# A change to a kernel

A Trainium2 kernel in raw Bass. Each change is traced through the code before it is run; then its result is given, and at the end why.

## The inputs

The reference program's inputs, by name, type and shape:

~~~text
L0_attn_x: float32 [16, 256, 128]
L0_attn_W: float32 [128, 384]
L0_ffn_router_w: float32 [8, 128]
L0_ffn_rg: float32 [8, 128, 512]
L0_ffn_ru: float32 [8, 128, 512]
L0_ffn_rd: float32 [8, 512, 128]
L0_ffn_sg: float32 [128, 1024]
L0_ffn_su: float32 [128, 1024]
L0_ffn_sd: float32 [1024, 128]
L1_attn_in_proj_weight: float32 [384, 128]
L1_attn_in_proj_bias: float32 [384]
L1_attn_out_proj_weight: float32 [128, 128]
L1_attn_out_proj_bias: float32 [128]
L1_ffn_w_red: float32 [128, 16]
L1_ffn_wg: float32 [8, 16]
L1_ffn_w1: float32 [8, 128, 512]
L1_ffn_b1: float32 [8, 512]
L1_ffn_w2: float32 [8, 512, 128]
L1_ffn_b2: float32 [8, 128]
~~~

## The kernel

This version passes the check below. Parts that the changes do not touch are left out, as marked.

~~~python
from contextlib import ExitStack
import numpy as np
import concourse.bass as bass
import concourse.mybir as mybir
F32 = mybir.dt.float32
BF16 = mybir.dt.bfloat16
I32 = mybir.dt.int32
U32 = mybir.dt.uint32
ALU = mybir.AluOpType
ACT = mybir.ActivationFunctionType
AX = mybir.AxisListType.X
P = 128
BATCH, SEQ, D = 16, 256, 128
T = BATCH * SEQ
NT = T // P
QT = SEQ // P
LN_EPS = 1e-5
NEG = -9e15
E0, I0, IS0 = 8, 512, 1024
CAP = 5 * T // 4 // E0
CT = CAP // P
SLOTS = E0 * CAP
HALF = CAP // 2
# ... lines 24 to 29 stand in the diff
MAX_BIAS = 8.0
PARTS = 3
TILE = 32
HG = P // TILE
KROWS = PARTS * PARTS * HD
LIN = KROWS
MROW = LIN + 2 * PARTS
KALL = MROW + PARTS
# ... lines 38 to 43 stand in the diff
E1, I1, GD = 8, 512, 16
TILES = NT + E1 - 1
ROW = D + 4
XR = 8
PART_TILES = 4
STATS_PARTS = NT // PART_TILES
ID_ROW = D + 1
NO_TOKEN = 1 << 20
W_ALL = 2 * I1 + I1 // P + D
EXP_LAG = 25
# ... lines 54 to 59 stand in the diff
TURN_OUT, COPY_OUT, OUT = BACK + 7, BACK + 9, BACK + 12
RESIDUAL, RESIDUAL_STATS, RESIDUAL_VARIANCE, ROOT_5 = BACK + 13, BACK + 14, BACK + 15, BACK + 16
NORM_5_0, NORM_5_1, TURN_5, COPY_5, ROUTER_5, LOGITS_5 = BACK + 18, BACK + 24, BACK + 27, BACK + 28, BACK + 31, BACK + 32
# ... lines 63 to 66 left out
QUADS = NT // QUAD
def bf16_parts(value):
    parts, rest = [], np.float32(value)
    for _ in range(PARTS):
# ... lines 71 to 94 left out
def alive(b, n):
    return not isinstance(b, int) or 0 <= b < n
def pipelined(eng, step, n, lag, peel=2, places=2, ahead=0):
    for b in range(peel):
        step(b, b % places)
    with eng.Fori(peel // places, (n - ahead) // places) as i:
        for k in range(places):
            step(places * i + k, k)
    for b in range(n - ahead, n + lag):
        step(b, b % places)
# ... lines 105 to 108 left out
def _build(nc, t, ctx):
# ... lines 110 to 113 left out
    bank = [ctx.enter_context(nc.psum_tensor(f"bank{n}", [P, 512], F32)) for n in range(8)]
    xw = sb("xw", [P, NT, ROW])
# ... lines 116 to 149 left out
    half = sb("half", [P, E1])
    tile_no = sb("tile_no", [P, TILES, E1])
    empty_row = sb("empty_row", [P, ROW])
    slot5 = sb("slot5", [P, NT, 1], U32)
    lg5 = sb("lg5", [P, NT, E1])
# ... lines 155 to 163 left out
    slope_row = sb("slope_row", [1, PARTS * NH])
    slope_col = sb("slope_col", [PARTS * NH, 1])
    ARENA = 36900
    arena = sb("arena", [P, ARENA])
    used = [0]
    def carve(shape, dt=F32):
        n = int(np.prod(shape[1:])) * (2 if dt == BF16 else 4) // 4
        a = arena[:, used[0]:used[0] + n]
        used[0] += n
        assert used[0] <= ARENA, used
        if dt != F32:
            a = a.bitcast(dt)
        if len(shape) > 2:
            names = "abcde"[:len(shape) - 1]
            a = a.rearrange(f"p ({' '.join(names)}) -> p {' '.join(names)}",
                            **{n: m for n, m in zip(names[1:], shape[2:])})
        return a
    hidden = carve([P, 2, IS0 // P, GT * P])
    after_hidden, used[0] = used[0], 0
# ... lines 183 to 196 left out
    rinv = carve([P, 2, QT])
    probsT = carve([P, QT, SEQ])
# ... lines 199 to 210 stand in the diff
    xg = carve([P, 2, CT, ID_ROW])
    xgT = carve([P, 2, CAP])
    eo = carve([P, 2, CT, D])
    r_rms = carve([P, NT])
    rk = [carve([P, NT, 2]) for _ in range(4)]
    send_rows = carve([P, 4, 2, ID_ROW])
    send_slot = sb("send_slot", [P, 4, 2], U32)
    after_routed = used[0]
# ... lines 219 to 224 stand in the diff
    norm3 = carve([P, 2, QT, 2])
    h3 = carve([P, 2, QT, D])
# ... lines 227 to 247 stand in the diff
    q_row = carve([P, SEQ], BF16)
    k_row = carve([P, SEQ], BF16)
    one_row = carve([P, SEQ], BF16)
    slope_rows = carve([P, SEQ], BF16)
    used[0] = after_routed
# ... lines 253 to 255 left out
    used[0] = 0
# ... lines 257 to 307 left out
    sent = [sem(f"sent{k}") for k in range(4)]
    gu_mm = sem("gu_mm")
    sil_done = sem("sil_done")
    hid_done = sem("hid_done")
    down_mm = sem("down_mm")
    down_read = sem("down_read")
# ... lines 314 to 323 left out
    back_rows_done = sem("back_rows_done")
# ... lines 325 to 341 left out
    qk3_in = [sem(f"qk3_in{k}") for k in range(RING)]
# ... lines 343 to 345 left out
    rows_set = sem("rows_set")
    factor_set = sem("factor_set")
    factored = sem("factored")
    rows_in = sem("rows_in")
# ... lines 350 to 403 left out
    part_dram = nc.dram_tensor("qk_parts", (2, 2, PARTS, P, SEQ), BF16).ap()
    def wait_apart(eng, *waits):
        for s, v in waits:
            eng.wait_ge(s, v)
            eng.sem_inc(waits_met, 1)
# ... lines 409 to 414 left out
    def _(sp):
        sp.dma_start(wqkv[:], t["L0_attn_W"]).then_inc(w_in, 16)
        for c in range(XC):
            n = NT // XC
            sp.dma_start(x[:, n * c:n * c + n, :], x_dram[:, n * c:n * c + n, :]).then_inc(x_in[c], 16)
        for dst, src in ((w3[:], t["w3"]), (w_out[:], t["w_out"]), (bqk[:], t["bqk"]),
                         (bv[:], t["bv"]), (bo[:], t["bo"].partition_broadcast(P))):
            sp.dma_start(dst, src).then_inc(w3_in, 16)
        sp.dma_start(w_router, t["L0_ffn_router_w"]).then_inc(w_shared_in, 16)
        sp.dma_start(w_sg, t["L0_ffn_sg"]).then_inc(w_shared_in, 16)
        sp.dma_start(w_su, t["L0_ffn_su"]).then_inc(w_shared_in, 16)
        sp.dma_start(w_sd, t["L0_ffn_sd"].rearrange("(c p) d -> p c d", p=P)).then_inc(w_shared_in, 16)
        for dst, src in ((w_redT[:], t["w_redT"]), (wgT[:], t["wgT"]), (wg_all[:], t["wg"].partition_broadcast(P))):
            sp.dma_start(dst, src).then_inc(w3_in, 16)
# ... lines 429 to 434 left out
                     empty_row[:].unsqueeze(1).to_broadcast([P, E1 * T // P, ROW])).then_inc(tables_in, 16)
        sp.wait_ge(slope_set, 2)
# ... lines 437 to 443 stand in the diff
        def load_expert(e, p):
            if alive(e, E0):
                if alive(e - 2, E0):
                    sp.wait_ge(xg_tr, e - 1)
                    sp.wait_ge(back_rows_done, e - 1)
# ... lines 449 to 452 left out
        load_weights(1, 1)
        for k in range(4):
# ... lines 455 to 471 stand in the diff
            if c >= 5:
# ... lines 473 to 495 stand in the diff
        sp.wait_ge(tables_in, 16)
        for n, (name, width) in enumerate((("w1", I1), ("w2", I1), ("b1", I1 // P))):
            at = (0, I1, 2 * I1)[n]
            sp.dma_start(w_all[:, :, at:at + width], t[name]).then_inc(tables_in, 16)
# ... lines 500 to 506 left out
        sp.wait_ge(sent5, 16 * NT)
        pipelined(sp, sorted_rows, TILES, 0, XR, XR, XR - 1)
# ... lines 509 to 511 left out
    def _(pool):
# ... lines 513 to 520 left out
        def rsqrt(n):
            lo = PART_TILES * (n % STATS_PARTS)
            r4 = rstd[:, lo:lo + PART_TILES]
            pool.wait_ge(var_done, n + 1)
            nc.gpsimd.tensor_scalar(r4, mean_var[:, lo:lo + PART_TILES, 1], LN_EPS, None, ALU.add).then_inc(eps_done, 1)
# ... lines 526 to 532 left out
        nc.gpsimd.iota(iota_e[:], pattern=[[0, NT], [1, E0]], base=0, channel_multiplier=0,
                       allow_small_or_imprecise_dtypes=True)
        nc.gpsimd.iota(back_id[:], pattern=[[2 * P, NT], [1, 2]], base=0, channel_multiplier=2,
                       allow_small_or_imprecise_dtypes=True)
        nc.gpsimd.iota(spare_slot[:], pattern=[[2 * P, NT], [1, 2]], base=SLOTS, channel_multiplier=2,
# ... lines 538 to 545 left out
        nc.gpsimd.memset(half[:], 0.5)
# ... lines 547 to 570 left out
        nc.gpsimd.tensor_tensor(inv_norm[:], inv_norm[:], half[:], ALU.pow).then_inc(norm_root, 1)
        def send(i):
            for k in range(4):
                if not isinstance(i, int):
                    pool.wait_ge(sent[k], 32 * i)
# ... lines 576 to 579 left out
            for k in range(4):
                for j in range(2):
                    nc.gpsimd.indirect_dma_start(out=xg_dram, out_offset=bass.IndirectOffsetOnAxis(ap=send_slot[:, k, j:j + 1], axis=0),
                                                 in_=send_rows[:, k, j, :], in_offset=None).then_inc(sent[k], 16)
# ... lines 584 to 586 left out
        with pool.Fori(1, NT // 4) as i:
# ... lines 588 to 593 left out
        def bias_strips():
            pool.wait_ge(slope_in, 16)
            strip(nc.gpsimd.iota(rel, pattern=[[1, SEQ + P]], base=-P, channel_multiplier=-1, allow_small_or_imprecise_dtypes=True))
            for h in range(FULL):
# ... lines 598 to 600 left out
                if n == PARTS:
# ... lines 602 to 604 left out
            for h in range(FULL, CLAMPED):
                f = factor[:, h - FULL, :]
                strip(nc.gpsimd.tensor_scalar(f, rel[:, P:P + SEQ], -SLOPES[h], MAX_BIAS, ALU.mult, ALU.add))
                strip(nc.gpsimd.tensor_scalar(f, f, 0.0, None, ALU.min))
            n = PARTS * NH
            strip(nc.gpsimd.memset(one_row[0:n], 1.0))
            strip(nc.gpsimd.iota(rel[0:n, 0:SEQ], pattern=[[1, SEQ]], base=0, channel_multiplier=0, allow_small_or_imprecise_dtypes=True))
            strip(nc.gpsimd.tensor_copy(q_row[0:n], rel[0:n, 0:SEQ]))
# ... lines 613 to 624 stand in the diff
                                             oob_is_err=False).then_inc(eo_out[p], 16)
        places(0)
# ... lines 627 to 632 left out
        def root(mean_var, shift, scale, done):
            nc.gpsimd.tensor_scalar(scale, mean_var[:, :, 1], LN_EPS, None, ALU.add).then_inc(root_step, 1)
# ... lines 635 to 654 left out
        def output_bias(c):
            pool.wait_ge(h3_done, c + 1)
            xs = x[:, QT * c:QT * c + QT, :]
            nc.gpsimd.tensor_tensor(xs, xs, bo[:].unsqueeze(1).to_broadcast([P, QT, D]), ALU.add).then_inc(bo_done, 1)
        def root5(e):
            pool.wait_ge(var5_done, e + 1)
            root(mv5[:, e % 2], xw[:, QT * e:QT * e + QT, D + 2], xw[:, QT * e:QT * e + QT, D + 3], rstd5_done)
        def apply_factor(n):
# ... lines 663 to 666 left out
            for k in range(QT):
                first = capped_from(h, k)
                if first < SEQ:
                    pr = prT3[:, n % PR, k, first:SEQ]
                    last = nc.gpsimd.tensor_tensor(pr, pr, factor[:, h - FULL, first - P * k:SEQ - P * k], ALU.mult)
# ... lines 672 to 680 left out
        def add5(q):
            found = picked_b[:, QUAD * q:QUAD * q + QUAD]
            pool.wait_ge(quad5, 2 * q + 1)
            nc.gpsimd.tensor_tensor(quad_sum[:, 0:2], found[:, 0:2], found[:, 2:4], ALU.add).then_inc(root_step, 1)
            pool.wait_ge(root_step, root_steps[0] + 1)
            nc.gpsimd.tensor_tensor(quad_sum[:, 2], quad_sum[:, 0], quad_sum[:, 1], ALU.add).then_inc(root_step, 1)
            root_steps[0] += 2
            pool.wait_ge(root_step, root_steps[0])
            nc.gpsimd.tensor_tensor(before_b[:], before_b[:], quad_sum[:, 2], ALU.add).then_inc(quad5, 1)
        for slot3 in range(FIRST_SLOT, LAST_SLOT):
# ... lines 691 to 713 left out
    def hidden_e(p):
        return hidden[:, p].rearrange("p c t -> p (c t)")[:, 0:I0 // P * CAP].rearrange("p (c t) -> p c t", t=CAP)
# ... lines 716 to 718 left out
    def _(dve):
        def link(ins):
            chain[0] += 1
            ins.then_inc(dve_chain, 1)
            dve.wait_ge(dve_chain, chain[0])
        def part_stats(k):
            dve.wait_ge(x_in[k * PART_TILES // (NT // XC)], 16)
# ... lines 726 to 735 left out
        def step(b, p):
# ... lines 737 to 746 left out
            if alive(c, BATCH):
# ... lines 748 to 751 left out
                for u in range(QT):
                    nc.vector.scalar_tensor_tensor(out=x[:, 2 * c + u, :], in0=bank[6 + q][:, P * u:P * u + P],
                                                   scalar=rinv[:, q, u:u + 1], in1=x[:, 2 * c + u, :],
                                                   op0=ALU.mult, op1=ALU.add).then_inc(att_done, 1)
# ... lines 756 to 765 left out
            if alive(c, BATCH):
# ... lines 767 to 776 left out
                for u in range(QT):
                    first = P * u
# ... lines 779 to 801 left out
        nc.vector.tensor_scalar(r_rms, ln_tmp[:], RMS_EPS, None, ALU.add).then_inc(ms_done, 1)
        def highest(values, best, lo=0, n=NT):
# ... lines 804 to 807 left out
        def first_of(index, onehot, lo=0, n=NT):
# ... lines 809 to 825 left out
        nc.vector.tensor_reduce(inv_norm[:], wg_all[:], AX, ALU.add).then_inc(sq_done, 1)
        logits, rest, rank = rt[0], rt[1], rt[2]
        weight, mine, fits, goes = rk
        def route_logits():
            dve.wait_ge(router_mm, NG)
# ... lines 831 to 841 left out
        def route_second():
            first_of(rs[2], oh[:, 1])
            nc.vector.tensor_tensor(rs[4], rs[3], rs[1], ALU.subtract).then_inc(d12_done, 1)
            nc.vector.tensor_tensor(picked_b, oh[:, 0], oh[:, 1], ALU.add).then_inc(picked, 1)
        def route_weights():
            dve.wait_ge(e2_done, 1)
            link(nc.vector.tensor_scalar(rs[6], rs[5], 1.0, None, ALU.add))
# ... lines 849 to 851 left out
        def route_rank(k):
            link(nc.vector.tensor_tensor(rt[3], oh[:, k], rank, ALU.mult))
            link(nc.vector.tensor_reduce(mine[:, :, k], rt[3], AX, ALU.add))
        def route_slots():
            link(nc.vector.tensor_scalar(fits, mine, float(CAP), None, ALU.is_lt))
            for k in range(2):
                last = nc.vector.scalar_tensor_tensor(out=goes[:, :, k], in0=rs[2 * k], scalar=float(CAP), in1=mine[:, :, k],
                                                      op0=ALU.mult, op1=ALU.add)
# ... lines 860 to 862 left out
            link(nc.vector.tensor_tensor(goes, goes, spare_slot[:], ALU.add))
# ... lines 864 to 895 left out
        def product(n, k, out, free):
            dve.wait_ge(sil_done, n + 1)
            if free is not None:
                dve.wait_ge(down_mm, free)
# ... lines 900 to 924 stand in the diff
                    nc.vector.tensor_copy(eo[:, p, 4, :], bank[7][:, 0:P]).then_inc(down_read, 1)
# ... lines 926 to 935 stand in the diff
            for u in range(QT):
                last = nc.vector.scalar_tensor_tensor(out=x[:, 2 * c + u, :], in0=given[:, p, 2 * u + k, :],
                                                      scalar=gate_w[:, 2 * c + u, k:k + 1], in1=x[:, 2 * c + u, :],
                                                      op0=ALU.mult, op1=ALU.add)
# ... lines 940 to 953 left out
        def row_max(n):
# ... lines 955 to 962 left out
            for u in range(QT):
                last = nc.vector.tensor_tensor_reduce(biased[n % 2 * QT + u], bank[n % 2][:, SEQ * u:SEQ * u + SEQ],
                                                      alibi[:, h, P * (1 - u):P * (1 - u) + SEQ], -1.0, BIG,
                                                      ALU.add, ALU.min, nmax3[:, c % 2, u, h:h + 1])
# ... lines 967 to 978 left out
        def divide(e, u):
            sums = bank[5][:].rearrange("p (n d) -> p n d", d=TILE)
            dve.wait_ge(ob_tr, QT * e + u + 1)
            nc.vector.reciprocal(rinv3[:, u], sums[:, :, HD]).then_inc(rinv3_done, 1)
# ... lines 983 to 985 left out
            nc.vector.tensor_tensor(o3[:, u].rearrange("p (h d) -> p h d", d=HD), sums[:, :, 0:HD],
                                    rinv3[:, u].unsqueeze(2).to_broadcast([P, NH, HD]), ALU.mult).then_inc(o3_done, 1)
        def residual(e):
            dve.wait_ge(bo_done, e + 1)
            dve.wait_ge(out3_mm, e + 1)
            xs = x[:, QT * e:QT * e + QT, :]
            nc.vector.tensor_tensor(xs, bank[5][:, 0:SEQ].rearrange("p (u d) -> p u d", d=D), xs, ALU.add).then_inc(res3_done, 1)
# ... lines 993 to 1042 left out
        for slot3 in range(FIRST_SLOT, LAST_SLOT):
# ... lines 1044 to 1083 left out
                residual(c)
            if (c := batch_at(slot3, RESIDUAL_STATS)) is not None:
# ... lines 1086 to 1091 stand in the diff
                                            op0=ALU.mult, op1=ALU.add))
        link(nc.vector.tensor_scalar(counts, counts, float(P - 1), None, ALU.add))
# ... lines 1094 to 1096 left out
        link(nc.vector.tensor_tensor_scan(upto, ones_t[:, 0:E1], counts, 0.0, ALU.mult, ALU.add))
        link(nc.vector.tensor_tensor(first, upto, counts, ALU.subtract))
        begun = oh.rearrange("p a t e -> p (a t e)")[:, 0:TILES * E1].rearrange("p (j e) -> p j e", e=E1)
        link(nc.vector.tensor_tensor(begun, tile_no[:], first.unsqueeze(1).to_broadcast([P, TILES, E1]), ALU.is_ge))
        link(nc.vector.tensor_reduce(owner, begun, AX, ALU.add))
        link(nc.vector.memset(upto[:, 0:1], 0.0))
        link(nc.vector.tensor_scalar(upto[:, 1:E1], counts[:, 0:E1 - 1], -1.0, float(T // P), ALU.mult, ALU.add))
        nc.vector.tensor_scalar(tile_expert[:], owner, -1.0, None, ALU.add)
        link(nc.vector.tensor_tensor(begun, begun, upto.unsqueeze(1).to_broadcast([P, TILES, E1]), ALU.mult))
        link(nc.vector.tensor_reduce(owner, begun, AX, ALU.add))
        link(nc.vector.tensor_tensor(owner, owner, tile_no[:, :, 0], ALU.add))
# ... lines 1108 to 1110 left out
        def tile_step(j, p):
            if alive(j, TILES):
# ... lines 1113 to 1115 left out
                nc.vector.tensor_scalar(hj[:, p % 2], xr[:, p, 0:D], xr[:, p, D + 3:D + 4], xr[:, p, D + 2:D + 3],
                                        ALU.mult, ALU.add).then_inc(hj_done, 1)
# ... lines 1118 to 1122 left out
            if alive(c, TILES):
# ... lines 1124 to 1126 left out
                nc.vector.scalar_tensor_tensor(out=rj[:, q2], in0=bank[4 + q2][:, 0:D], scalar=xr[:, r, D:D + 1],
                                               in1=xr[:, r, 0:D], op0=ALU.mult, op1=ALU.add).then_inc(rj_done, 1)
        pipelined(dve, tile_step, TILES, 3, XR, XR, XR - 1)
    @block.scalar
    def _(act):
# ... lines 1132 to 1165 left out
        pipelined(act, step, BATCH, 2, 4)
        def keep_xT(g, p):
            act.wait_ge(tr4_done, g + 1)
            nc.scalar.activation(xfT[:, bass.ds(GT * P * g, GT * P)], bank[p][:], ACT.Copy).then_inc(xfT_done, 1)
        pipelined(act, keep_xT, NG, 0)
        def silu(n, k, width):
            act.wait_ge(gu_mm, n + 1)
            if not isinstance(n, int) or n >= 2:
                act.wait_ge(hid_done, n - 1)
            nc.scalar.activation(sil[:, k, 0:width], bank[2 + k][:, 0:width], ACT.Silu).then_inc(sil_done, 1)
        def shared(g, p):
            for c in range(8):
                silu(8 * g + c, c % 2, GT * P)
# ... lines 1179 to 1196 stand in the diff
            if n >= PR:
                act.wait_ge(pv3_mm, n // HG - PR // HG + 1)
            nc.scalar.activation(prT3[:, n % PR].rearrange("p k t -> p (k t)"), bank[2 + n % 2][:], ACT.Exp).then_inc(exp3_done, 1)
        def keep_group(g):
            act.wait_ge(pv3_mm, g + 1)
            c, k = divmod(g, NH // HG)
            if k == 0 and c >= 1:
                act.wait_ge(ob_tr, QT * c)
            nc.scalar.activation(oTu[:, k, :], bank[4][:, 0:SEQ], ACT.Copy).then_inc(po_copied, 1)
# ... lines 1206 to 1219 left out
        def values(c):
            act.wait_ge(v3_mm, c + 1)
            if c >= VRING:
                act.wait_ge(pv3_mm, NH // HG * (c - VRING + 1))
            for u in range(QT):
                last = nc.scalar.activation(v3[:, c % VRING, u, :, 0:HD],
                                            bank[6][:, SEQ + D * u:SEQ + D * u + D].rearrange("p (h d) -> p h d", d=HD), ACT.Copy)
# ... lines 1227 to 1234 left out
        def copy_max(c):
# ... lines 1236 to 1238 left out
            nc.scalar.activation(max_rows[0:PARTS * NH, c % 2], bank[6][0:PARTS * NH, 0:P].bitcast(BF16), ACT.Copy).then_inc(max_rows_done, 1)
        def send_max(c):
            wait_apart(act, (max_rows_done, c + 1))
            act.dma_start(qs[MROW:KALL, c % RING], max_rows[0:PARTS * NH, c % 2]).then_inc(max_in[c % 2], 16)
        def copy_oT(e):
# ... lines 1244 to 1246 left out
            nc.scalar.activation(oT3, bank[5][:, 0:SEQ], ACT.Copy).then_inc(oT3_done, 1)
        def norm5(e, u):
# ... lines 1249 to 1253 left out
            last = nc.scalar.activation(h5[:, e % 2, u, :], x[:, i, :], ACT.Identity, scale=xw[:, i, D + 3:D + 4],
# ... lines 1255 to 1257 left out
        def turned5(e):
# ... lines 1259 to 1261 left out
            nc.scalar.activation(h5T, bank[7][:, 0:SEQ], ACT.Copy).then_inc(h5T_done, 1)
        def keep_logits(e):
            act.wait_ge(router5_mm, e + 1)
            nc.scalar.activation(lg5[:, QT * e:QT * e + QT, :].rearrange("p t e -> p (t e)"), bank[7][:, SEQ:SEQ + QT * E1], ACT.Copy).then_inc(lg5_done, 1)
        def exp5(q):
# ... lines 1267 to 1273 stand in the diff
            if n is not None:
                exponent(n)
            n = head_at(slot3, KEEP)
            if n is not None and n % HG == HG - 1:
                keep_group(n // HG)
# ... lines 1279 to 1301 left out
                turned5(c)
            if (c := batch_at(slot3, LOGITS_5)) is not None:
# ... lines 1304 to 1309 stand in the diff
                if alive(j - 2, TILES):
                    act.wait_ge(up_mm, j - 1)
# ... lines 1312 to 1321 left out
        pipelined(act, tile_step, TILES, 1, 4, 4, 3)
    @block.tensor
    def _(pe):
# ... lines 1325 to 1381 left out
        pipelined(pe, step, BATCH, 2, 4)
        pe.wait_ge(w_shared_in, 64)
        def turn_rows(g):
# ... lines 1385 to 1387 left out
            for j in range(GT):
                last = nc.tensor.transpose(bank[g % 2][:, P * j:P * j + P], xf[:, GT * g + j, :], ident[:])
            last.then_inc(tr4_done, 1)
        def route(g):
            pe.wait_ge(xfT_done, g + 1)
            for i in range(GT * g, GT * g + GT):
                last = nc.tensor.matmul(bank[6][:, E0 * i:E0 * i + E0], xfT[:, P * i:P * i + P], w_router, start=True, stop=True)
# ... lines 1395 to 1397 left out
        for g in range(NG):
            if g + 1 < NG:
# ... lines 1400 to 1411 left out
        def gate_up(n, k, width, wg, wu, rhs):
            if not isinstance(n, int) or n >= 2:
                pe.wait_ge(hid_done, n - 1)
            nc.tensor.matmul(bank[2 + k][:, 0:width], wg, rhs, start=True, stop=True)
# ... lines 1416 to 1422 stand in the diff
                            xfT[:, bass.ds(512 * g, 512)])
                if isinstance(g, int) and g == 0 and c == 5:
                    pe.wait_ge(picked, 1)
# ... lines 1426 to 1434 stand in the diff
                    for j in range(GT):
                        for f in range(8):
# ... lines 1437 to 1443 stand in the diff
                if alive(s - 1, E0):
                    pe.wait_ge(xgT_done, s)
# ... lines 1446 to 1449 left out
            for k in range(8):
                if alive(e, E0):
                    c, half = k // 2, k % 2
# ... lines 1453 to 1464 stand in the diff
                                                    hidden_e(p)[:, f, P * j:P * j + P], w_ed[:, p, f, :],
# ... lines 1466 to 1471 stand in the diff
            if c >= 1:
                pe.wait_ge(v3_done, c)
# ... lines 1474 to 1496 left out
        def score(n):
            c, h = divmod(n, NH)
# ... lines 1499 to 1505 stand in the diff
            for u in range(QT):
                last = nc.tensor.matmul(bank[n % 2][:, SEQ * u:SEQ * u + SEQ], qs[0:rows, c % RING, h, P * u:P * u + P],
                                        ks[0:rows, c % RING, h, :], start=True, stop=True)
            last.then_inc(s3_mm, 1)
        def turn_max(c):
# ... lines 1511 to 1517 left out
            for u in range(QT):
                last = nc.tensor.transpose(bank[6][0:PARTS * NH, P // 2 * u:P // 2 * u + P // 2].bitcast(BF16),
                                           max_part[:, u].rearrange("p a h -> p (a h)"), ident_b[:])
            last.then_inc(max_tr, 1)
        def score_turned(n):
# ... lines 1523 to 1527 left out
            for k in range(QT):
                out = bank[2 + n % 2][:, SEQ * k:SEQ * k + SEQ]
                biases = range(BIAS_PARTS[h]) if h < FULL else ()
                last = nc.tensor.matmul(out, ks[0:KALL, c % RING, h, P * k:P * k + P], qs[0:KALL, c % RING, h, :],
# ... lines 1532 to 1536 left out
        def weigh(g, u):
            c, k = divmod(g, NH // HG)
            if u == 0:
                pe.wait_ge(exp3_done, HG * (g + 1))
                if k * HG < CLAMPED:
                    pe.wait_ge(factored, factors_to(HG * g + HG - 1))
                if k == 0:
# ... lines 1544 to 1549 stand in the diff
            if u == QT - 1:
                last.then_inc(pv3_mm, 1)
        def turn_back(e, u):
            pe.wait_ge(po_copied, NH // HG * (e + 1))
# ... lines 1554 to 1557 left out
            for g in range(NH // HG):
                last = nc.tensor.transpose(bank[5][:, P * g:P * g + P], oTu[:, g, P * u:P * u + P], ident[:])
            last.then_inc(ob_tr, 1)
        def turn_out(e):
            pe.wait_ge(o3_done, QT * (e + 1))
            for u in range(QT):
                last = nc.tensor.transpose(bank[5][:, P * u:P * u + P], o3[:, u, :], ident[:])
            last.then_inc(oT3_tr, 1)
        def project_out(e):
            pe.wait_ge(oT3_done, e + 1)
            for u in range(QT):
                last = nc.tensor.matmul(bank[5][:, D * u:D * u + D], oT3[:, P * u:P * u + P], w_out[:], start=True, stop=True)
            last.then_inc(out3_mm, 1)
        def turn5(e):
# ... lines 1572 to 1575 left out
            for u in range(QT):
                last = nc.tensor.transpose(bank[7][:, P * u:P * u + P], h5[:, e % 2, u, :], ident[:])
            last.then_inc(tr5, 1)
        def route5(e):
# ... lines 1580 to 1582 left out
            for u in range(QT):
                last = nc.tensor.matmul(bank[7][:, SEQ + E1 * u:SEQ + E1 * u + E1], h5T[:, P * u:P * u + P], w_gate[:], start=True, stop=True)
# ... lines 1585 to 1598 left out
                             before_b[:].unsqueeze(1).to_broadcast([P, QUAD, E1]), start=False, stop=True).then_inc(count5_mm, 1)
        for slot3 in range(FIRST_SLOT, LAST_SLOT):
# ... lines 1601 to 1606 stand in the diff
            if n is not None:
                score_turned(n)
            n = head_at(slot3, WEIGH_0)
            if n is not None and n % HG == HG - 1:
                weigh(n // HG, 0)
            n = head_at(slot3, WEIGH_1)
            if n is not None and n % HG == HG - 1:
                weigh(n // HG, 1)
            if (c := batch_at(slot3, TURN)) is not None:
                turn(c)
            if (c := batch_at(slot3, VALUE)) is not None:
# ... lines 1618 to 1623 stand in the diff
                turn_back(c, 0)
            if (c := batch_at(slot3, TURN_1)) is not None:
# ... lines 1626 to 1663 left out
        pipelined(pe, tile_step, TILES, 2, 4, 4, 3)
# ... lines 1665 to 1698 left out
~~~

## The check

Each version is built for the chip and then run in the instruction-level simulator with its race detector on. The run must end, and the outputs must be finite and agree with the reference within bounds. A version can fail by a data race, a semaphore race, a deadlock, NaN or inf, wrong values, a read of memory that it has not written, or a refusal by the build. The simulator fills memory that was never written with NaN and refuses most reads of bytes that still belong to an earlier tile.

## Change 1, to the kernel above

~~~diff
--- before.py
+++ after.py
@@ -24,6 +24,10 @@
 RMS_EPS = float(np.finfo(np.float32).eps)
 GT = 4
 NG = NT // GT
+NGM = NG - 2
+CHUNKS = IS0 // P
+LATER = CHUNKS * (NG - NGM)
+BEGUN = CHUNKS * NGM + 8 * E0
 BIG = 3e38
 NH, HD = 16, 8
 SLOPES = [float(np.float32(2.0 ** (-0.5 * (i + 1)))) for i in range(NH)]
@@ -38,6 +42,7 @@
 FULL = 2
 CLAMPED = 9
 RING = 4
+ROWS_FIRST = 16 * (5 * RING - 3)
 PR = 3 * HG
 VRING = 5
 QK_SCALE = float(HD) ** -0.5
@@ -54,6 +59,13 @@
 COMBINE_0, COMBINE_1, STATS, VARIANCE, ROOT, NORM_0, NORM_1, OUTPUT_BIAS = -42, -41, -38, -37, -36, -34, -33, -29
 TURN, HT, QK, Q_COPY, K_COPY, PARTS_QK, VALUE, VALUES = -32, -31, -27, -26, -25, -24, -25, -21
 SPLIT_MAX_0, SPLIT_MAX_1, TURN_MAX, COPY_MAX, SEND_MAX = NH + 1, NH + 2, NH + 4, NH + 5, NH + 6
+LATER_FIRST = 8
+LATER_GATE = {8: -20, 9: -8, 10: -6, 11: 0, 12: 1, 13: 6, 14: 9, 15: 12}
+LATER_UP = {8: -20, 9: -8, 10: -6, 11: 0, 12: 3, 13: 8, 14: 10, 15: 13}
+LATER_SILU = {8: -19, 9: -8, 10: -6, 11: -3, 12: 1, 13: 6, 14: 9, 15: 12}
+LATER_PRODUCT = {8: -19, 9: -8, 10: -4, 11: 0, 12: 4, 13: 9, 14: 11, 15: 14}
+LATER_DOWN = [{-25: (1, 2, 3)}, {15: (0,), 17: (1,), 18: (2,), 19: (3,)}]
+LATER_ADD = [-18, 20]
 FACTOR, WEIGH_0, WEIGH_1, KEEP = EXP_LAG + 2, EXP_LAG + 6, EXP_LAG + 7, EXP_LAG + 8
 BACK = NH - 1 + KEEP + 1
 TURN_0, DIVIDE_0, TURN_1, DIVIDE_1 = BACK, BACK + 2, BACK + 3, BACK + 4
@@ -199,12 +211,14 @@
     used[0] = max(used[0], after_hidden)
     xf = carve([P, NT, D])
     xfT = carve([P, T])
-    used[0] += 2 * GT * (D + P)
     w_router = carve([P, E0])
     w_sg = carve([P, IS0])
     w_su = carve([P, IS0])
     w_sd = carve([P, IS0 // P, D])
     sil = carve([P, 2, GT * P])
+    after_sil = used[0]
+    hidden_later = carve([P, CHUNKS, GT * P])
+    used[0] = after_sil
     w_eg = carve([P, 2, I0])
     w_eu = carve([P, 2, I0])
     w_ed = carve([P, 2, I0 // P, D])
@@ -219,6 +233,15 @@
     used[0] = 0
     qs = carve([P, RING, NH, SEQ], BF16)
     ks = carve([P, RING, NH, SEQ], BF16)
+    prT3 = carve([P, PR, QT, SEQ])
+    oTu = carve([P, NH // HG, SEQ])
+    rinv3 = carve([P, QT, NH])
+    o3 = carve([P, QT, D])
+    oT3 = carve([P, SEQ])
+    bn5 = carve([P, 2, QT, 6])
+    mv5 = carve([P, 2, QT, 2])
+    h5 = carve([P, 2, QT, D])
+    h5T = carve([P, SEQ])
     given = carve([P, 2, 2 * QT, D])
     bn3 = carve([P, 2, QT, 6])
     mv = carve([P, 2, QT, 2])
@@ -227,21 +250,12 @@
     hT3 = carve([P, SEQ])
     qkf = carve([P, 2, SEQ])
     part = carve([P, 2, PARTS, SEQ], BF16)
-    v3 = carve([P, VRING, QT, NH, TILE])
     biased = [rt[k].rearrange("p t e -> p (t e)") for k in range(4)]
     nmax3 = carve([P, 2, QT, NH])
     max_rest = carve([P, QT, NH])
     max_part = carve([P, QT, PARTS, NH], BF16)
     max_rows = carve([P, 2, SEQ], BF16)
-    oTu = carve([P, NH // HG, SEQ])
-    rinv3 = carve([P, QT, NH])
-    o3 = carve([P, QT, D])
-    oT3 = carve([P, SEQ])
-    prT3 = carve([P, PR, QT, SEQ])
-    bn5 = carve([P, 2, QT, 6])
-    mv5 = carve([P, 2, QT, 2])
-    h5 = carve([P, 2, QT, D])
-    h5T = carve([P, SEQ])
+    v3 = carve([P, VRING, QT, NH, TILE])
     used[0] = max(used[0], after_routed)
     strip_a = carve([P, sum(BIAS_PARTS[:FULL]), SEQ + P], BF16)
     factor = carve([P, FACTORS, SEQ])
@@ -437,7 +451,7 @@
         sp.dma_start(slope_col[:], slope_row[:]).then_inc(slope_in, 16)
         def load_weights(e, p):
             if alive(e - 2, E0):
-                sp.wait_ge(down_mm, NG + e - 1)
+                sp.wait_ge(down_mm, NGM + e - 1)
             sp.dma_start(w_eg[:, p], t["L0_ffn_rg"][bass.ds(e, 1)].rearrange("a d f -> d (a f)")).then_inc(ew_in[p], 16)
             sp.dma_start(w_eu[:, p], t["L0_ffn_ru"][bass.ds(e, 1)].rearrange("a d f -> d (a f)")).then_inc(ew_in[p], 16)
             sp.dma_start(w_ed[:, p], t["L0_ffn_rd"][bass.ds(e, 1)].rearrange("a (c f) d -> f (a c) d", f=P)).then_inc(ew_in[p], 16)
@@ -455,17 +469,23 @@
             sp.wait_ge(sent[k], 32 * NT // 4)
         pipelined(sp, load_expert, E0, 0, 4)
         def replicate(c):
+            if c == 2:
+                sp.wait_ge(rows_in, ROWS_FIRST + 128)
             wait_apart(sp, (parts_done, c + 1), *([(qk3_in[(c - 2) % RING], 128 * ((c - 2) // RING + 1))] if c >= 2 else []))
             sp.dma_start(part_dram[c % 2].rearrange("w a p t -> p (w a) t"), part.rearrange("p w a t -> p (w a) t")).then_inc(parts_out[c % 2], 16)
             wait_apart(sp, (parts_out[c % 2], 16 * (c // 2 + 1)), *([(st3_mm, NH * (c - RING + 1))] if c >= RING else []))
             rows = part_dram[c % 2].rearrange("w a (d h) t -> w (a d) h t", d=HD)
             n = PARTS * HD
-            for i in range(PARTS):
-                sp.dma_start(qs[n * i:n * i + n, c % RING], rows[0]).then_inc(qk3_in[c % RING], 16)
-                left = n - HD * i
-                sp.dma_start(ks[n * i:n * i + left, c % RING], rows[1, HD * i:n]).then_inc(qk3_in[c % RING], 16)
-                if i:
-                    sp.dma_start(ks[n * i + left:n * i + n, c % RING], rows[1, 0:HD * i]).then_inc(qk3_in[c % RING], 16)
+            for lo, hi in ((0, NH // 2), (NH // 2, NH)) if c == 0 else ((0, NH),):
+                landed = rows_in if lo else qk3_in[c % RING]
+                if lo:
+                    sp.wait_ge(rows_in, ROWS_FIRST)
+                for i in range(PARTS):
+                    sp.dma_start(qs[n * i:n * i + n, c % RING, lo:hi], rows[0][:, lo:hi]).then_inc(landed, 16)
+                    left = n - HD * i
+                    sp.dma_start(ks[n * i:n * i + left, c % RING, lo:hi], rows[1, HD * i:n][:, lo:hi]).then_inc(landed, 16)
+                    if i:
+                        sp.dma_start(ks[n * i + left:n * i + n, c % RING, lo:hi], rows[1, 0:HD * i][:, lo:hi]).then_inc(landed, 16)
         def load_given(c):
             if c >= 2:
                 wait_apart(sp, (comb_done, c - 1))
@@ -473,23 +493,30 @@
                 wait_apart(sp, (max_in[(c - 5) % 2], 16 * ((c - 5) // 2 + 1)))
             sp.dma_start(given[:, c % 2].rearrange("p (u k) d -> p u (k d)", u=QT),
                          back_dram[2 * SEQ * c:2 * SEQ * (c + 1)].rearrange("(u p k) d -> p u (k d)", u=QT, p=P)).then_inc(given_in[c % 2], 16)
+        def constant_rows(rows, rings):
+            for dst, first, src in rows:
+                for r in rings:
+                    sp.dma_start(dst[first:first + PARTS, r], src[0:PARTS * NH]).then_inc(rows_in, 16)
+        sp.wait_ge(rows_set, 1)
+        sp.wait_ge(gu_mm, 8 * NGM)
+        key_rows = (ks, LIN, slope_rows), (ks, LIN + PARTS, k_row), (ks, MROW, one_row)
+        constant_rows(key_rows, range(RING - 1))
+        sp.wait_ge(down_mm, NGM + E0)
+        constant_rows(((qs, LIN, q_row), (qs, LIN + PARTS, slope_rows)), range(RING))
         for k in range(2):
             sp.wait_ge(eo_out[k], 16 * CT * E0 // 2)
         load_given(0)
         load_given(1)
-        sp.wait_ge(rows_set, 1)
-        for r in range(RING):
-            for dst, first, src in ((qs, LIN, q_row), (qs, LIN + PARTS, slope_rows), (ks, LIN, slope_rows),
-                                    (ks, LIN + PARTS, k_row), (ks, MROW, one_row)):
-                sp.dma_start(dst[first:first + PARTS, r], src[0:PARTS * NH]).then_inc(rows_in, 16)
         load_given(2)
         replicate(0)
         load_given(3)
-        sp.wait_ge(rows_in, 16 * 5 * RING)
         replicate(1)
         for c in range(BATCH):
             if alive(c + 4, BATCH):
                 load_given(c + 4)
+            if c + 2 == RING - 1:
+                sp.wait_ge(gu_mm, BEGUN + 2 * LATER)
+                constant_rows(key_rows, (RING - 1,))
             if alive(c + 2, BATCH):
                 replicate(c + 2)
         sp.wait_ge(st3_mm, NH * BATCH)
@@ -613,12 +640,16 @@
             strip(nc.gpsimd.tensor_scalar(k_row[0:n], rel[0:n, 0:SEQ], -1.0, None, ALU.mult))
             nc.gpsimd.tensor_scalar(slope_rows[0:n], one_row[0:n], slope_col[:, 0:1], None, ALU.mult).then_inc(rows_set, 1)
         bias_strips()
+        for k in range(4):
+            pool.wait_ge(sent[k], 32 * NT // 4)
+        pool.wait_ge(rows_set, 1)
+        nc.gpsimd.memset(v3.rearrange("p b u h d -> p (b u h d)"), 1.0).then_inc(rows_set, 1)
         def places(e):
             pool.wait_ge(xg_in[e % 2], 16 * (e // 2 + 1))
             nc.gpsimd.tensor_copy(back_row[:, e, :, 0], xg[:, e % 2, :, D]).then_inc(back_rows_done, 1)
         def give_back(e):
             p = e % 2
-            wait_apart(pool, (back_rows_done, e + 1), (down_read, NG + e + 1))
+            wait_apart(pool, (back_rows_done, e + 1), (down_read, NGM + e + 1))
             for j in range(CT):
                 nc.gpsimd.indirect_dma_start(out=back_dram, out_offset=bass.IndirectOffsetOnAxis(ap=back_row[:, e, j, :], axis=0),
                                              in_=eo[:, p, j, :], in_offset=None, bounds_check=2 * T - 1,
@@ -900,25 +931,25 @@
             nc.vector.tensor_tensor(out, sil[:, k, 0:out.shape[1]], bank[4 + k][:, 0:out.shape[1]], ALU.mult).then_inc(hid_done, 1)
         def shared(g, p):
             for c in range(8):
-                if alive(g, NG):
-                    product(8 * g + c, c % 2, hidden[:, p, c, :], g - 1 if alive(g - 2, NG) else None)
+                if alive(g, NGM):
+                    product(8 * g + c, c % 2, hidden[:, p, c, :], g - 1 if alive(g - 2, NGM) else None)
                     if isinstance(g, int):
                         between_products(8 * g + c)
                 d, q = g - 1, 1 - p
-                if c == 4 and alive(d, NG):
+                if c == 4 and alive(d, NGM):
                     dve.wait_ge(down_mm, d + 1)
                     xs = x[:, bass.ds(GT * d, GT), :]
                     nc.vector.tensor_tensor(xs, bank[6 + q][:].rearrange("p (j d) -> p j d", d=D), xs, ALU.add).then_inc(down_read, 1)
-        pipelined(dve, shared, NG, 1, 4)
+        pipelined(dve, shared, NGM, 1, 4)
         def routed(s, p):
             e, q = s - 1, 1 - p
             for k in range(8):
                 if alive(e, E0):
                     c, half = k // 2, k % 2
-                    product(8 * NG + 8 * e + k, half, hidden_e(q)[:, c, HALF * half:HALF * half + HALF], NG + e - 1 if alive(e - 2, E0) else NG)
+                    product(8 * NGM + 8 * e + k, half, hidden_e(q)[:, c, HALF * half:HALF * half + HALF], NGM + e - 1 if alive(e - 2, E0) else NGM)
                 d = s - 2
                 if k == 4 and alive(d, E0):
-                    dve.wait_ge(down_mm, NG + d + 1)
+                    dve.wait_ge(down_mm, NGM + d + 1)
                     if alive(d - 2, E0):
                         dve.wait_ge(eo_out[p], eo_count(d, p))
                     nc.vector.tensor_copy(eo[:, p, 0:4, :], bank[6][:].rearrange("p (j d) -> p j d", d=D))
@@ -926,10 +957,24 @@
         pipelined(dve, routed, E0, 2, 4)
         dve.wait_ge(w3_in, 128)
         link(nc.vector.tensor_scalar(bqk[:, 0:1], bqk[:, 0:1], QK_SCALE, None, ALU.mult))
-        link(nc.vector.memset(v3.rearrange("p b u h d -> p (b u h d)"), 1.0))
+        def later_product(i):
+            dve.wait_ge(sil_done, BEGUN + i + 1)
+            dve.wait_ge(gu_mm, BEGUN + 2 * i + 2)
+            if i % CHUNKS == 0:
+                dve.wait_ge(down_mm, NGM + E0 + i // CHUNKS)
+                dve.wait_ge(back_rows_done, E0)
+            nc.vector.tensor_tensor(hidden_later[:, i % CHUNKS, :], sil[:, i % 2], bank[3][:], ALU.mult).then_inc(hid_done, 1)
+        def later_add(g):
+            dve.wait_ge(down_mm, NGM + E0 + g + 1)
+            xs = x[:, GT * (NGM + g):GT * (NGM + g) + GT, :]
+            nc.vector.tensor_tensor(xs, bank[4 + g][:].rearrange("p (j d) -> p j d", d=D), xs, ALU.add).then_inc(down_read, 1)
+        for i in range(LATER_FIRST):
+            later_product(i)
         def combine(c, k):
             p = c % 2
             if k == 0:
+                if QT * c == GT * NGM:
+                    dve.wait_ge(down_read, NGM + E0 + NG - NGM)
                 dve.wait_ge(given_in[p], 16 * (c // 2 + 1))
             else:
                 dve.wait_ge(comb_a, 2 * c + 2)
@@ -1086,6 +1131,12 @@
                 residual_stats(c)
             if (c := batch_at(slot3, RESIDUAL_VARIANCE)) is not None:
                 residual_variance(c)
+            for i, at in LATER_PRODUCT.items():
+                if slot3 == at:
+                    later_product(i)
+            for g in range(NG - NGM):
+                if slot3 == LATER_ADD[g]:
+                    later_add(g)
         counts, first, upto = tile_rs[:, 0], tile_rs[:, 1], tile_rs[:, 2]
         dve.wait_ge(count5_mm, QUADS + 1)
         link(nc.vector.scalar_tensor_tensor(out=counts, in0=iota_e[:, 0, :], scalar=-float(T), in1=bank[7][:, 0:E1],
@@ -1179,18 +1230,18 @@
                 if isinstance(g, int) and 8 * g + c == 6:
                     act.wait_ge(d12_done, 1)
                     nc.scalar.activation(rs[5], rs[4], ACT.Exp).then_inc(e2_done, 1)
-        pipelined(act, shared, NG, 0)
+        pipelined(act, shared, NGM, 0)
         def routed(s, p):
             if alive(s, E0):
                 act.wait_ge(xg_tr, s + 1)
                 if alive(s - 2, E0):
-                    act.wait_ge(gu_mm, 8 * NG + 8 * (s - 1))
+                    act.wait_ge(gu_mm, 8 * NGM + 8 * (s - 1))
                 nc.scalar.activation(xgT[:, p, 0:512], bank[0][:], ACT.Copy)
                 nc.scalar.activation(xgT[:, p, 512:CAP], bank[1][:, 0:P], ACT.Copy).then_inc(xgT_done, 1)
             e = s - 1
             if alive(e, E0):
                 for k in range(8):
-                    silu(8 * NG + 8 * e + k, k % 2, HALF)
+                    silu(8 * NGM + 8 * e + k, k % 2, HALF)
         pipelined(act, routed, E0, 1, 4)
         def exponent(n):
             act.wait_ge(st3_mm, n + 1)
@@ -1267,7 +1318,13 @@
             act.wait_ge(picked5, q + 1)
             less = oh[:, 1, QUAD * q:QUAD * q + QUAD]
             nc.scalar.activation(less, less, ACT.Exp).then_inc(exp5_done, 1)
-        act.wait_ge(rows_set, 1)
+        def later_silu(i):
+            act.wait_ge(gu_mm, BEGUN + 2 * i + 1)
+            act.wait_ge(hid_done, BEGUN + i - 1)
+            nc.scalar.activation(sil[:, i % 2], bank[2][:], ACT.Silu).then_inc(sil_done, 1)
+        for i in range(LATER_FIRST):
+            later_silu(i)
+        act.wait_ge(rows_set, 2)
         nc.scalar.activation(factor.rearrange("p h t -> p (h t)"), factor.rearrange("p h t -> p (h t)"), ACT.Exp).then_inc(factor_set, 1)
         for slot3 in range(FIRST_SLOT, LAST_SLOT):
             n = head_at(slot3, EXP_LAG + 1)
@@ -1304,6 +1361,9 @@
                 keep_logits(c)
             if (q := quad_at(slot3, EXP_5)) is not None:
                 exp5(q)
+            for i, at in LATER_SILU.items():
+                if slot3 == at:
+                    later_silu(i)
         def tile_step(j, p):
             if alive(j, TILES):
                 act.wait_ge(trj, j + 1)
@@ -1416,7 +1476,7 @@
             nc.tensor.matmul(bank[4 + k][:, 0:width], wu, rhs, start=True, stop=True).then_inc(gu_mm, 1)
         def shared(g, p):
             for c in range(8):
-                if alive(g, NG):
+                if alive(g, NGM):
                     if c == 0:
                         pe.wait_ge(xfT_done, g + 1)
                     gate_up(8 * g + c, c % 2, 512, w_sg[:, P * c:P * c + P], w_su[:, P * c:P * c + P],
@@ -1426,9 +1486,9 @@
                     pe.wait_ge(gate_done, 1)
                     count(count_mm)
                 d, q = g - 1, 1 - p
-                if c == 1 and alive(d, NG):
+                if c == 1 and alive(d, NGM):
                     pe.wait_ge(hid_done, 8 * (d + 1))
-                    if alive(d - 2, NG):
+                    if alive(d - 2, NGM):
                         pe.wait_ge(down_read, d - 1)
                     elif d == 1:
                         pe.wait_ge(slots_done, 1)
@@ -1437,7 +1497,7 @@
                             last = nc.tensor.matmul(bank[6 + q][:, D * j:D * j + D], hidden[:, q, f, P * j:P * j + P],
                                                     w_sd[:, f, :], start=(f == 0), stop=(f == 7))
                     last.then_inc(down_mm, 1)
-        pipelined(pe, shared, NG, 1, 4)
+        pipelined(pe, shared, NGM, 1, 4)
         def routed(s, p):
             if alive(s, E0):
                 pe.wait_ge(xg_in[p], 8 * (s - p) + 16)
@@ -1453,12 +1513,12 @@
                     if k == 0:
                         pe.wait_ge(xgT_done, e + 1)
                         pe.wait_ge(ew_in[q], 24 * (e - q) + 48)
-                    gate_up(8 * NG + 8 * e + k, half, HALF, w_eg[:, q, P * c:P * c + P], w_eu[:, q, P * c:P * c + P],
+                    gate_up(8 * NGM + 8 * e + k, half, HALF, w_eg[:, q, P * c:P * c + P], w_eu[:, q, P * c:P * c + P],
                             xgT[:, q, HALF * half:HALF * half + HALF])
                 d = s - 2
                 if k == 1 and alive(d, E0):
-                    pe.wait_ge(hid_done, 8 * NG + 8 * (d + 1))
-                    pe.wait_ge(down_read, NG + d)
+                    pe.wait_ge(hid_done, 8 * NGM + 8 * (d + 1))
+                    pe.wait_ge(down_read, NGM + d)
                     for j in range(CT):
                         for f in range(I0 // P):
                             last = nc.tensor.matmul(bank[6 + j // 4][:, D * (j % 4):D * (j % 4) + D],
@@ -1466,6 +1526,27 @@
                                                     start=(f == 0), stop=(f == I0 // P - 1))
                     last.then_inc(down_mm, 1)
         pipelined(pe, routed, E0, 2, 4)
+        def later_gate(i):
+            c = i % CHUNKS
+            pe.wait_ge(sil_done, BEGUN + i)
+            nc.tensor.matmul(bank[2][:], w_sg[:, P * c:P * c + P], xfT[:, 512 * (NGM + i // CHUNKS):512 * (NGM + i // CHUNKS) + 512],
+                             start=True, stop=True).then_inc(gu_mm, 1)
+        def later_up(i):
+            c = i % CHUNKS
+            pe.wait_ge(hid_done, BEGUN + i)
+            nc.tensor.matmul(bank[3][:], w_su[:, P * c:P * c + P], xfT[:, 512 * (NGM + i // CHUNKS):512 * (NGM + i // CHUNKS) + 512],
+                             start=True, stop=True).then_inc(gu_mm, 1)
+        def later_down(g, j):
+            pe.wait_ge(hid_done, BEGUN + CHUNKS * (g + 1))
+            for f in range(CHUNKS):
+                last = nc.tensor.matmul(bank[4 + g][:, D * j:D * j + D], hidden_later[:, f, P * j:P * j + P], w_sd[:, f, :],
+                                        start=(f == 0), stop=(f == CHUNKS - 1))
+            if j == GT - 1:
+                last.then_inc(down_mm, 1)
+        for i in range(LATER_FIRST):
+            later_gate(i)
+            later_up(i)
+        later_down(0, 0)
         pe.wait_ge(w3_in, 128)
         def turn(c):
             pe.wait_ge(h3_done, c + 1)
@@ -1499,7 +1580,11 @@
             if h == 0:
                 pe.wait_ge(qk3_in[c % RING], 128 * (c // RING + 1))
             if n == 0:
-                pe.wait_ge(rows_in, 16 * 5 * RING)
+                pe.wait_ge(rows_in, ROWS_FIRST)
+            if n == NH // 2:
+                pe.wait_ge(rows_in, ROWS_FIRST + 128)
+            if n == NH * (RING - 1):
+                pe.wait_ge(rows_in, 16 * 5 * RING + 128)
             rows = KROWS if h < CLAMPED else MROW
             if n >= 2:
                 pe.wait_ge(max3_done, n - 1)
@@ -1544,6 +1629,8 @@
                     pe.wait_ge(v3_done, c + 1)
                 if g >= 1:
                     pe.wait_ge(po_copied, g)
+                else:
+                    pe.wait_ge(down_read, NGM + E0 + NG - NGM)
             for j in range(HG):
                 last = nc.tensor.matmul(bank[4][TILE * j:TILE * j + TILE, 0:SEQ], v3[:, c % VRING, u, HG * k + j, :],
                                         prT3[:, (HG * g + j) % PR, u, :], start=(u == 0), stop=(u == QT - 1))
@@ -1601,6 +1688,11 @@
             n = head_at(slot3, 0)
             if n is not None:
                 score(n)
+            for i in range(LATER_FIRST, LATER):
+                if slot3 == LATER_GATE[i]:
+                    later_gate(i)
+                if slot3 == LATER_UP[i]:
+                    later_up(i)
             if (q := quad_at(slot3, COUNT_5)) is not None:
                 count5(q)
             n = head_at(slot3, EXP_LAG)
@@ -1618,6 +1710,9 @@
                 project_v(c)
             if (c := batch_at(slot3, QK)) is not None:
                 project_qk(c)
+            for g in range(NG - NGM):
+                for j in LATER_DOWN[g].get(slot3, ()):
+                    later_down(g, j)
             if (c := batch_at(slot3, TURN_MAX)) is not None:
                 turn_max(c)
             if (c := batch_at(slot3, TURN_0)) is not None:
~~~

### Trace

1. Hunks in order.
- Constants: NGM = 6, CHUNKS = 8, LATER = 16, BEGUN = 48 + 64 = 112, ROWS_FIRST = 16·17 = 272, and slot tables for later_* work.
- Arena: a 2048-word gap goes, `hidden_later` overlays what follows `sil`, and the third phase's buffers are reordered with `v3` last.
- SP: `load_weights` offset, `replicate(0)` split by heads over `qk3_in[0]` and `rows_in`, constant rows issued earlier and ring 3 late.
- Pool: `v3` memset moved here (`rows_set` 2), `give_back` offset.
- DVE: NGM offsets, `later_product`, `later_add`, a wait in `combine`.
- ACT: offsets, `later_silu`, `rows_set` 2.
- PE: offsets, `later_gate` (bank 2), `later_up` (bank 3), `later_down` (banks 4, 5), `rows_in` waits, and a `down_read` wait in `weigh`.

2. Shared loop with n = 6. `pipelined(..., 6, 1, 4)` runs b = 0..3, Fori(2, 3) for 4 and 5, then b = 6. The last down has d = 5, q = 1, bank 7. Counts end at gu_mm 48, hid_done 48, down_mm 6, down_read 6. Routed d = 0 waits `down_read` 6, so banks 6 and 7 are drained. Routed ends at gu_mm, sil_done and hid_done 112, with down_mm and down_read at 14. `between_products` does its work at integer g 0..3 as before.

3. Arena in words. The attention scratch (lines 183 to 196) is left out, so its size is unseen. With the base at after_hidden = 8192: xf 8192..12288, xfT ..16384, w_router ..16392, w_sg ..17416, w_su ..18440, w_sd ..19464, sil ..20488. Then hidden_later 20488..24584 lies over w_eg ..21512, w_eu ..22536, w_ed ..23560 and xg ..24850. After those: xgT ..26130, eo ..27410, r_rms and rk ..27698, send_rows ..28730.

4. Third phase: qs 0..8192, ks ..16384, prT3 ..22528, oTu ..23552, rinv3/o3/oT3/bn5/mv5/h5/h5T ..24896, given ..25920, bn3/mv/norm3 ..25960, h3 ..26472, hT3 ..26728, qkf ..27240, part ..28008, the max buffers ..28408, v3 ..33528. This is a permutation of the old list, so its end is unchanged; after_routed is smaller. No space is added.

5. Does `hidden_later` overwrite live data? `later_product(0)` waits `down_mm` 14 (expert weights and xg transposes read, PE being in order) and `back_rows_done` 8 (Pool's read of xg's id column). Given starts at 24896, above 24584, so its early loads miss it. Product 8 waits `down_mm` 15, which the j = 3 part of `later_down(0, ...)` gives at PE slot -25. Closed.

6. prT3, oTu and h5 lie over w_sg..hidden_later. The first prT3 write is `exponent(0)` at slot 26, after `st3_mm` from `score_turned(0)` at slot 25. PE's last `later_down` is at slot 19, and matmuls complete in program order. PE had waited hid_done 128 there, which covers the sil reads.

7. given, bn3 and h3 lie over xgT and eo. SP waits `down_mm` 14 and all of `eo_out` before `load_given(0)`; DVE follows `given_in`, and ACT's h3 follows that chain. The reads are over.

8. v3 28408..33528 touches the tail of send_rows and possibly strip scratch at after_routed. Pool waits `sent[k]` 256 for each k, then `rows_set` 1, before the memset. The sends have landed and the strip chain has ended. ACT waits `rows_set` 2 before writing v3; PE follows `v3_done`.

9. Constant rows. Rings 0..2 of ks are 8192..14336, over xf and xfT groups 0..3. SP has waited `sent` and now `gu_mm` 48, by which groups 0..5 are read. qs equals hidden, and its rows wait `down_mm` 14. xfT groups 6 and 7 are 15360..16384, in ring 3; those rows and `replicate(3)` wait `gu_mm` 112 + 32 = 144, after the last `later_up` matmul.

10. Can `rows_in` waits be met by the wrong increments? There are 9 + 8 = 17 DMAs, giving 272. The second half of `replicate(0)` adds 8·16 = 128 only after SP's wait for 272, making 400. Ring 3 adds 48 after SP waited 400 in `replicate(2)`, making 448. PE waits 272 at n = 0, 400 at n = 8 and 448 at n = 48. Each is a full total, as the Trainium skill's DMA page requires of completion counts. `qk3_in[0]` gets its 128 from the first half. `part_dram[0]` is rewritten at c = 2 only after 400 and `qk3_in[0]` 128.

11. Banks. `later_gate(i)` waits sil_done 112 + i, so bank 2's reader is done; `later_up(i)` waits hid_done 112 + i, so bank 3's is. The first trip also clears routed use of banks 2..5. `later_silu(i)` waits hid_done 111 + i, the product that read sil[i % 2] two trips back. `later_product(i)` waits gu_mm 114 + 2i. The PSUM page counts two engines in one bank as a collision even at disjoint columns; gate and up use separate banks. `weigh` g = 0 waits `down_read` 16 = 6 + 8 + 2, covering banks 4 and 5. `score_turned(0)` follows PE's wait for hid_done 128. The banks of `turn` and `project_qk` are in omitted lines.

12. Does each `later_down` group accumulate safely? Each j runs f = 0..7 in a row with start at f = 0; a later j clears bits in the bank but earlier columns are already complete. Data stays.

13. Slot tables, deadlock. i = 8: PE -20, ACT -19, DVE -19. i = 9: all -8. i = 10: -6, -6, -4. i = 11: silu at ACT slot -3, but its gate is at PE slot 0. Can PE reach it while ACT stands at -3? On PE, batch 1 has QK at -11 and VALUE at -9; `turn(2)` is at slot 0 but issued after `later_gate(11)`, so its need for ACT's norms at -2 and -1 comes later. `score(0)` needs rows from batch 0's copies, at -26 and -25. PE reaches it.

14. i = 12: gate 1, silu 1, up 3, product 4; `up(12)` needs product 11 from DVE slot 0. i = 13: 6, 6, 8, 9. i = 14: 9, 9, 10, 11; `up(14)` needs product 13 at DVE 9, whose up is at PE 8. i = 15: 12, 12, 13, 14. Down at 15..19, add at 20. No later-work wait points back.

15. SP at c = 1 waits `gu_mm` 144 (PE slot 13) before `replicate(3)`, needed at n = 48. `load_given(5)` comes first and already waits `max_in` from slot 22. `load_given(6)` serves combine(6) at slot 54. No cycle.

16. x columns 24..31: `later_add` writes 24..27 and 28..31; `combine(12)` waits `down_read` 16, since 2·12 = 4·6. The operands have one PSUM input each and are fp32, legal on DVE.

17. Nothing printed fails. The riskiest access is `hidden_later` over expert weights and xg, closed by the `down_mm` 14 and `back_rows_done` 8 waits; next is silu 11 ahead of its gate, closed by PE's issue order at slot 0. Remaining risk lies in the unseen scratch size and unseen banks. The forecast is a pass.

Verdict before the run: it passes the check (chance of passing: 82 in 100).

### Result

The version passed the check. It also gave the right result on a Trainium2 chip.

## Why change 1 passed

A near version failed with a data race:

~~~text
RaceCondition: Single-core race (core 0)
WRITE(arena) without proper synchronization with prior op READ(arena) which is Pool instruction #306, but this WRITE is only synchronized with Pool instructions through #300.
Prior Instruction I-1410 :  PL TensorCopy wait:S[xg_in0]>=64 out=[dt.uint32@back_row_set+30:[[40, 128], [1, 5]]] in=[dt.float32@arena_set+23688:[[36900, 128], [129, 5]]]  update:S[back_rows_done]++1
Current Instruction I-3624 : DVE TensorTensor wait:S[gu_mm]>=126 out=[dt.float32@arena_set+23560:[[36900, 128], [1, 512]]] in=[dt.float32@arena_set+19464:[[36900, 128], [1, 512]], dt.float32@bank3_set:[[512, 128], [1, 512]]] op=AluOpType.mult  update:S[hid_done]++1
~~~

From that version to this one:

~~~diff
--- before.py
+++ after.py
@@ -963,4 +963,5 @@
             if i % CHUNKS == 0:
                 dve.wait_ge(down_mm, NGM + E0 + i // CHUNKS)
+                dve.wait_ge(back_rows_done, E0)
             nc.vector.tensor_tensor(hidden_later[:, i % CHUNKS, :], sil[:, i % 2], bank[3][:], ALU.mult).then_inc(hid_done, 1)
         def later_add(g):
~~~

The tightest place is `hidden_later`, carved from `after_sil` over the expert buffers. From the printed carves it spans words 20488 to 24584, and `xg` starts at 23560. Products 6 and 7 therefore write over `xg`, whose id column Pool copies in `places(e)`.

`dve.wait_ge(down_mm, NGM + E0 + i // CHUNKS)` asks for 14 at i = 0. That orders PE's reads of the weights and of `xg`, but it covers Pool's id copies only in part. `load_expert` makes SP wait `back_rows_done` e - 1 before it loads expert e, and PE waits for that load, so 14 covers the copies of experts 0 to 5 and says nothing about those of experts 6 and 7. The added `dve.wait_ge(back_rows_done, E0)` asks for all eight copies, and the later products follow it in DVE's program.

The near version lacks only that line. Its message matches: the write at `arena_set+23560` with `S[gu_mm]>=126` is product 6 (112 + 12 + 2; 20488 + 6·512). The read at 23688 is 23560 + 128, and `S[xg_in0]>=64` makes it `places(6)`. DVE was ordered with Pool only through #300, while the read is #306. Product 7 covers 24072 to 24584, which meets both halves of `xg`; its clash with `places(7)` is likely, since the message does not name it.

The deciding rule, that a write over another engine's read needs an ordering wait, comes from the message. The passing run and the correct chip result agree with the wait.

The trace in hindsight. The forecast was right. Step 5 decided it: it named the overlay, `down_mm` 14 for PE's reads and `back_rows_done` 8 for "Pool's read of xg's id column", which is the pair in the near version's message. It did not single out products 6 and 7 as the writers over `xg`. Recounted, the arena bounds in steps 3 and 4, the totals 272, 400 and 448 in step 10, and the slots in steps 13 to 15 hold.

Steps 3 and 17 left the attention scratch size open, step 8 the strip scratch, step 11 the banks of `turn` and `project_qk`, and step 13 leaned on partly unprinted engine loops. The pass settles that the build found space and that these checked runs met no race or deadlock there.

To carry over. When a new buffer is laid over an old one, list every engine that reads the old bytes, including a small side read such as an id column, and find a wait in the first writer that covers each. A count from one reader does not cover another reader that it never waited for.
